# A change to a kernel

A Trainium2 kernel in Tile. Each change is traced through the code before it is run; then its result is given, and at the end why.

## The inputs

From the reference program:

~~~python
kernel_name = 'mk_seq_preln_d1_jaxref_r4_29c9e0'
_drawn_inputs = setup_inputs
def setup_inputs(seed: int=0):
    np.random.seed(seed)
    _w = jnp.asarray
    def _L0_attn_setup():
        import jax, jax.numpy as jnp
        import numpy as np
        NUM_HEADS = 16
        def _l2_normalize_complex(z):
            n = jnp.sqrt(jnp.sum(jnp.abs(z) ** 2, axis=-1, keepdims=True))
            return z / n
        key = jax.random.key(seed)
        k1, k2, k3, k4 = jax.random.split(key, 4)
        B, S, D = (4, 1024, 512)
        scale = 1.0 / np.sqrt(D)
        return {'x': jax.random.normal(k1, (B, S, D), dtype=jnp.float32), 'W_q': jax.random.normal(k2, (D, D), dtype=jnp.float32) * scale, 'W_kv': jax.random.normal(k3, (D, D), dtype=jnp.float32) * scale, 'W_o': jax.random.normal(k4, (D, D), dtype=jnp.float32) * scale}
    _L0_attn_in = _L0_attn_setup()
    def _L0_ffn_setup():
        import jax, jax.numpy as jnp
        import numpy as np
        B, S, H, I = (1, 64, 512, 1536)
        def _quantized_matmul(x, w, scale):
            wq = w.astype(jnp.float8_e4m3fn).astype(x.dtype)
            y = jnp.einsum('bsi,io->bso', x, wq)
            return y * scale
        key = jax.random.key(seed)
        ks = jax.random.split(key, 7)
        return {'x': jax.random.normal(ks[0], (B, S, H), dtype=jnp.float32), 'gate_w': jax.random.normal(ks[1], (H, I), dtype=jnp.float32) * 0.02, 'up_w': jax.random.normal(ks[2], (H, I), dtype=jnp.float32) * 0.02, 'down_w': jax.random.normal(ks[3], (I, H), dtype=jnp.float32) * 0.02, 'gate_scale': jax.random.uniform(ks[4], (I,), dtype=jnp.float32, minval=0.5, maxval=1.5), 'up_scale': jax.random.uniform(ks[5], (I,), dtype=jnp.float32, minval=0.5, maxval=1.5), 'down_scale': jax.random.uniform(ks[6], (H,), dtype=jnp.float32, minval=0.5, maxval=1.5)}
    _L0_ffn_in = _L0_ffn_setup()
    _d = {'L0_attn_x': _L0_attn_in['x'], 'L0_attn_W_q': _L0_attn_in['W_q'], 'L0_attn_W_kv': _L0_attn_in['W_kv'], 'L0_attn_W_o': _L0_attn_in['W_o'], 'L0_ffn_gate_w': _L0_ffn_in['gate_w'], 'L0_ffn_up_w': _L0_ffn_in['up_w'], 'L0_ffn_down_w': _L0_ffn_in['down_w'], 'L0_ffn_gate_scale': _L0_ffn_in['gate_scale'], 'L0_ffn_up_scale': _L0_ffn_in['up_scale'], 'L0_ffn_down_scale': _L0_ffn_in['down_scale']}
    _x0 = _d['L0_attn_x']
    _d['L0_attn_x'] = jax.random.normal(jax.random.fold_in(jax.random.key(seed), 1), (4, 512, 512), dtype=_x0.dtype)
    del _x0
    return _d
def setup_inputs(seed=0):
    import zlib
    import numpy as np
    out = dict(_drawn_inputs(seed))
    spreads = {}
    factors = {}
    for name, (base, spread) in spreads.items():
        noise = np.random.default_rng([zlib.crc32(name.encode()), seed]).standard_normal(out[name].shape)
        drawn = base * np.exp(spread * noise) if base else spread * noise
        out[name] = jnp.asarray(drawn.astype(out[name].dtype))
    for name, factor in factors.items():
        out[name] = (out[name] * factor).astype(out[name].dtype)
    return out
~~~

## The kernel

This version passes the check below.

~~~python
from contextlib import ExitStack
import concourse.bass as bass
import concourse.tile as tile
from concourse import mybir
from concourse._compat import with_exitstack
F32 = mybir.dt.float32
I32 = mybir.dt.int32
F32R = mybir.dt.float32r
AF = mybir.ActivationFunctionType
ALU = mybir.AluOpType
AX = mybir.AxisListType
PSUM = bass.MemoryType.PSUM
P = 128
HD = 32
HK = HD // 2
EPS = 1e-5
E4M3_MIN_NORMAL = 2.0**-6
E4M3_OVERFLOW = 464.0
ROUNDER = 1.5 * 2.0**20
DOWN = 2.0**-40
HUGE = 2.0**127
@with_exitstack
def tile_fft_attention_then_fp8_ffn(
    ctx: ExitStack,
    tc: tile.TileContext,
    x: bass.AP,
    w_q: bass.AP,
    w_kv: bass.AP,
    w_oT: bass.AP,
    gate_w: bass.AP,
    up_w: bass.AP,
    down_w: bass.AP,
    gate_scale: bass.AP,
    up_scale: bass.AP,
    down_scale: bass.AP,
    tables: bass.AP,
    out: bass.AP,
):
    nc = tc.nc
    B, S, D = x.shape
    FF = gate_w.shape[1]
    H = D // HD
    KC = D // P
    MC = FF // P
    TC = S // P
    NB = FF // S
    ctx.enter_context(tc.manual_schedule())
    const = ctx.enter_context(tc.tile_pool(name="const", bufs=1))
    big = ctx.enter_context(tc.tile_pool(name="big", bufs=6))
    work = ctx.enter_context(tc.tile_pool(name="work", bufs=2))
    ps = ctx.enter_context(tc.tile_pool(name="ps", bufs=2, space=PSUM))
    dram = ctx.enter_context(tc.tile_pool(name="dram", bufs=1, space=bass.MemoryType.DRAM))
    chunks = [(b, c) for b in range(B) for c in range(TC)]
    N = len(chunks)
    tab = const.tile([P, 4, P], F32, name="tab")
    nc.sync.dma_start(tab[:, :2, :], tables[:, :2, :])
    fwd, ident, inv, tri = (tab[:, i, :] for i in range(4))
    xt = {}
    def load_x(i):
        b, c = chunks[i]
        t = work.tile([P, D], F32, tag="x", name=f"x_{b}_{c}", bufs=6)
        nc.sync.dma_start(t, x[b, c * P : (c + 1) * P, :])
        xt[i] = t
    def big_tile(name, dtype=F32):
        return big.tile([P, KC, D], dtype, tag="big", name=name)
    raw = []
    for i, w in enumerate((w_q, w_kv, w_oT)):
        t = big_tile(f"raw{i}")
        for j in range(KC):
            nc.sync.dma_start(t[:, j, :], w[j * P : (j + 1) * P, :])
            if (i, j) == (0, 1):
                load_x(0)
        raw.append(t)
        if i == 0:
            load_x(1)
        elif i == 1:
            nc.sync.dma_start(tab[:, 2:, :], tables[:, 2:, :])
            load_x(2)
    gus = const.tile([P, 2, MC], F32, name="gus")
    dsc = const.tile([P, D], F32, name="dsc")
    nc.scalar.dma_start(gus[:, 0, :], gate_scale)
    nc.scalar.dma_start(gus[:, 1, :], up_scale)
    nc.scalar.dma_start(dsc, down_scale.partition_broadcast(P))
    over = const.tile([P, 1], F32, name="over")
    nc.gpsimd.memset(over, -E4M3_OVERFLOW * DOWN * HUGE)
    table = const.tile([P, 1], F32, name="table")
    nc.gpsimd.memset(table, 0.0)
    nc.scalar.activation(table, table, AF.Silu)
    nhalf = const.tile([P, H], F32, name="nhalf")
    nc.gpsimd.memset(nhalf, -0.5)
    tri_r = const.tile([P, P], F32R, name="tri_r")
    wg = const.tile([P, KC, FF], F32R, name="wg")
    wu = const.tile([P, KC, FF], F32R, name="wu")
    wd = const.tile([P, MC, D], F32R, name="wd")
    y_all = dram.tile([B, TC, P, D], F32, name="y_all")
    wq = big_tile("wq")
    wkv = big_tile("wkv")
    wo = big_tile("wo")
    def fold_in(w, r):
        pw = [ps.tile([P, D], F32, tag="acc", name=f"pw{i}", bufs=4) for i in range(KC)]
        for j in range(KC):
            for i in range(KC):
                nc.tensor.matmul(
                    pw[i][:, j * P : (j + 1) * P],
                    lhsT=r[:, j, i * P : (i + 1) * P],
                    rhs=fwd,
                    start=True,
                    stop=True,
                )
        for i in range(KC):
            (nc.scalar.copy, nc.vector.tensor_copy)[i % 2](w[:, i, :], pw[i])
    def fold_out(w, r):
        for j in range(KC):
            pw = ps.tile([P, D], F32, tag="acc", name="pw", bufs=4)
            nc.tensor.matmul(pw, lhsT=inv, rhs=r[:, j, :], start=True, stop=True)
            nc.scalar.copy(w[:, j, :], pw)
    U1 = 12
    QN = 1024
    QH = QN // D
    units = []
    for n in range(NB):
        for dst, src in ((wg, gate_w), (wu, up_w), (wd, down_w)):
            for k in range(0, KC, QH):
                if src is down_w:
                    to = dst[:, n * KC + k : n * KC + k + QH, :]
                else:
                    to = dst[:, k : k + QH, n * D : (n + 1) * D]
                units.append((to, src, n, k))
    staged = {}
    quant = {}
    def load_unit(u):
        _, src, n, k = units[u]
        if k == 0:
            t = big_tile("rawf")
            if src is down_w:
                rows = src[n * KC * P : (n + 1) * KC * P, :]
            else:
                rows = src[:, n * D : (n + 1) * D]
            nc.sync.dma_start(t, rows.rearrange("(k p) n -> p k n", p=P))
            staged[u] = staged[u + 1] = t
    def quant_abs(u):
        if u >= len(units):
            return
        k = units[u][3]
        w = staged[u][:, k : k + QH, :]
        a = work.tile([P, QH, D], F32, tag="qa", name=f"qa_{u}")
        nc.scalar.activation(a, w, AF.Abs, scale=DOWN)
        quant[u] = (w, a)
    def quant_step(u):
        if u not in quant:
            return
        w, a = quant[u]
        m = work.tile([P, QH, D], F32, tag="qm", name=f"qm_{u}", bufs=1)
        nc.vector.tensor_scalar(
            m.bitcast(I32), a.bitcast(I32), 0x7F800000, None, ALU.bitwise_and
        )
        if u < U1:
            nc.scalar.activation(a, a, AF.Identity, scale=HUGE, bias=over)
        else:
            nc.gpsimd.tensor_scalar(a, a, -E4M3_OVERFLOW * DOWN, HUGE, ALU.add, ALU.mult)
        quant[u] = (w, a, m)
    def quant_floor(u):
        if u in quant:
            _, a, m = quant[u]
            nc.vector.scalar_tensor_tensor(m, a, E4M3_MIN_NORMAL * DOWN, m, ALU.max, ALU.max)
    def quant_round(u, part=None):
        if u in quant:
            w, a, m = quant[u]
            if part != 1:
                nc.vector.scalar_tensor_tensor(a, m, ROUNDER / DOWN, w, ALU.mult, ALU.add)
            if part != 0:
                nc.vector.scalar_tensor_tensor(
                    units[u][0], m, -ROUNDER / DOWN, a, ALU.mult, ALU.add
                )
    def stats(src, name):
        st = work.tile([P, 6], F32, tag="st6", name=f"st_{name}", bufs=3)
        nc.vector.bn_stats(st, src)
        mv = work.tile([P, 2], F32, tag="mv", name=f"mv_{name}", bufs=5)
        nc.vector.bn_aggr(mv, st)
        rstd = work.tile([P, 1], F32, tag="rstd", name=f"rstd_{name}", bufs=5)
        nc.vector.tensor_scalar(rstd, mv[:, 1:2], EPS, None, ALU.add)
        nc.gpsimd.tensor_tensor(rstd, rstd, nhalf[:, 0:1], ALU.pow)
        return mv, rstd
    def normed(src, mv_rstd, name):
        mv, rstd = mv_rstd
        xn = work.tile([P, D], F32, tag="xn", name=f"xn_{name}", bufs=3)
        nc.vector.tensor_scalar(xn, src, mv[:, 0:1], rstd, ALU.subtract, ALU.mult)
        return xn
    def transpose(src, name):
        pt = ps.tile([P, KC, P], F32, tag="tp", name=f"pt_{name}")
        for k in range(KC):
            nc.tensor.transpose(pt[:, k, :], src[:, k * P : (k + 1) * P], ident)
        return pt
    def heads(t):
        return t.rearrange("p (h f) -> p h f", f=HD)
    st_x, xns, xnTs, pqs, sss, rns, qns, kns, carries, cums, qvs, qvTs, pos = (
        {} for _ in range(13)
    )
    def nm(i):
        return "%d_%d" % chunks[i]
    def x_stats(i):
        st_x[i] = stats(xt[i], f"a{nm(i)}")
    def x_norm(i):
        xns[i] = normed(xt[i], st_x.pop(i), f"a{nm(i)}")
    def x_transpose(i):
        pt = transpose(xns.pop(i), f"a{nm(i)}")
        xnTs[i] = work.tile([P, KC, P], F32, tag="T", name=f"xnT_{nm(i)}", bufs=3)
        nc.scalar.copy(xnTs[i], pt)
    def spectrum(i, j):
        if j == 1:
            pqs[i] = {}
        pq = ps.tile([P, D], F32, tag="acc", name=f"pq{j}_{nm(i)}", bufs=4)
        w = (wq, wkv)[j]
        for k in range(KC):
            nc.tensor.matmul(
                pq, lhsT=xnTs[i][:, k, :], rhs=w[:, k, :], start=k == 0, stop=k == KC - 1
            )
        pqs[i][j] = pq
    def squares(i, j):
        sq = work.tile([P, D], F32, tag="tmp", name=f"sq{j}_{nm(i)}")
        nc.scalar.activation(sq, pqs[i][j], AF.Square)
        ss = work.tile([P, H], F32, tag=f"ss{j}", name=f"ss{j}_{nm(i)}")
        nc.vector.tensor_reduce(ss, heads(sq), AX.X, ALU.add)
        sss[i, j] = ss
    def norms(i, j):
        rns[i, j] = work.tile([P, H], F32, tag=f"rn{j}", name=f"rn{j}_{nm(i)}")
        nc.gpsimd.tensor_tensor(rns[i, j], sss.pop((i, j)), nhalf, ALU.pow)
    def scaled(i, j, t):
        nc.vector.tensor_tensor(
            heads(t),
            heads(pqs[i][j]),
            rns[i, j].unsqueeze(2).to_broadcast([P, H, HD]),
            ALU.mult,
        )
    def k_scaled(i):
        kn = work.tile([P, D], F32, tag="kn", name=f"kn_{nm(i)}")
        scaled(i, 1, kn)
        if i in carries:
            row = carries.pop(i)
            nc.vector.tensor_tensor(kn[:1, :], kn[:1, :], row, ALU.add)
        kh = work.tile([P, D], F32R, tag="kh", name=f"kh_{nm(i)}", bufs=3)
        kl = work.tile([P, D], F32R, tag="kl", name=f"kl_{nm(i)}", bufs=3)
        nc.scalar.copy(kh, kn)
        kns[i] = (kn, kh, kl)
    def k_low(i):
        kn, kh, kl = kns[i]
        nc.vector.tensor_tensor(kl, kn, kh.bitcast(F32), ALU.subtract)
    def q_scaled(i):
        qns[i] = work.tile([P, D], F32, tag="qn", name=f"qn_{nm(i)}")
        scaled(i, 0, qns[i])
    def running(i):
        cum = ps.tile([P, D], F32, tag="b", name=f"cum_{nm(i)}")
        for n, v in enumerate(kns[i][1:]):
            nc.tensor.matmul(cum, lhsT=tri_r, rhs=v, start=n == 0, stop=n == 1)
        cums[i] = cum
    def carry(i):
        if chunks[i][1] + 1 < TC:
            end = work.tile([P, D], F32, tag="end", name=f"end_{nm(i)}")
            nc.scalar.copy(end[P - 32 :, :], cums[i][P - 32 :, :])
            row = work.tile([1, D], F32, tag="row", name=f"row_{nm(i)}")
            nc.scalar.dma_start(row, end[P - 1 :, :])
            carries[i + 1] = row
    def products(i):
        qn, cum = qns.pop(i), cums.pop(i)
        qv = work.tile([P, D], F32, tag="qv", name=f"qv_{nm(i)}")
        cross = work.tile([P, D], F32, tag="cross", name=f"cross_{nm(i)}", bufs=1)
        qh, ch, xh = heads(qn), heads(cum), heads(cross)
        nc.vector.tensor_tensor(qv, qn, cum, ALU.mult)
        nc.vector.tensor_tensor(xh[:, :, :HK], qh[:, :, :HK], ch[:, :, HK:], ALU.mult)
        nc.vector.tensor_tensor(xh[:, :, HK:], qh[:, :, HK:], ch[:, :, :HK], ALU.mult)
        qvs[i] = (qv, cross)
    def combined(i):
        qv, cross = qvs[i]
        vh, xh = heads(qv), heads(cross)
        nc.gpsimd.tensor_tensor(
            vh[:, :, 1:HK], vh[:, :, 1:HK], vh[:, :, HK + 1 :], ALU.subtract
        )
        nc.gpsimd.tensor_tensor(
            vh[:, :, HK + 1 :], xh[:, :, 1:HK], xh[:, :, HK + 1 :], ALU.add
        )
    def v_transpose(i):
        pt = transpose(qvs.pop(i)[0], f"v{nm(i)}")
        qvTs[i] = work.tile([P, KC, P], F32, tag="T", name=f"qvT_{nm(i)}", bufs=3)
        nc.scalar.copy(qvTs[i], pt)
    def project(i):
        po = ps.tile([P, D], F32, tag="b", name=f"po_{nm(i)}")
        qvT = qvTs.pop(i)
        for k in range(KC):
            nc.tensor.matmul(
                po, lhsT=qvT[:, k, :], rhs=wo[:, k, :], start=k == 0, stop=k == KC - 1
            )
        pos[i] = po
    def finish(i):
        b, c = chunks[i]
        y = xt.pop(i)
        nc.vector.tensor_tensor(y, pos.pop(i), y, ALU.add)
        nc.sync.dma_start(y_all[b, c], y)
    ys, yhs, yls, st_y = {}, {}, {}, {}
    def load_y(b):
        ys[b] = big_tile(f"ys_{b}")
        nc.sync.dma_start(ys[b], y_all[b].rearrange("c p d -> p c d"))
    def y_stats(b, c):
        st_y[b, c] = stats(ys[b][:, c, :], f"f{b}_{c}")
    def y_norm(b, c):
        if c == 0:
            yhs[b] = big_tile(f"yh_{b}", F32R)
            yls[b] = big_tile(f"yl_{b}", F32R)
        xns["y", b, c] = normed(ys[b][:, c, :], st_y.pop((b, c)), f"f{b}_{c}")
    def y_transpose(b, c):
        pt = transpose(xns.pop(("y", b, c)), f"f{b}_{c}")
        s = slice(c * P, (c + 1) * P)
        hi, lo = yhs[b][:, :, s], yls[b][:, :, s]
        nc.scalar.copy(hi, pt)
        nc.vector.tensor_tensor(lo, pt, hi.bitcast(F32), ALU.subtract)
    def ffn(b, on_pe, between, behind):
        yh, yl = yhs.pop(b), yls.pop(b)
        y = ys.pop(b)
        fused = {}
        pd = []
        for m in range(MC + 1):
            if m < MC:
                pgu = []
                for j, w in enumerate((wg, wu)):
                    p = ps.tile([P, S], F32, tag="b", name=f"gu{j}_{b}_{m}")
                    for k in range(KC):
                        for v in (yh, yl):
                            nc.tensor.matmul(
                                p,
                                lhsT=w[:, k, m * P : (m + 1) * P],
                                rhs=v[:, k, :],
                                start=k == 0 and v is yh,
                                stop=k == KC - 1 and v is yl,
                            )
                    pgu.append(p)
                    if j == 0:
                        on_pe(m, 0)
                g = work.tile([P, S], F32, tag="tmp", name=f"g_{b}_{m}")
                nc.scalar.activation(g, pgu[0], AF.Silu, scale=gus[:, 0, m : m + 1])
                f = work.tile([P, S], F32, tag="qn", name=f"f_{b}_{m}")
                nc.vector.scalar_tensor_tensor(
                    f, pgu[1], gus[:, 1, m : m + 1], g, ALU.mult, ALU.mult
                )
                fh = work.tile([P, S], F32R, tag="kh", name=f"fh_{b}_{m}", bufs=3)
                fl = work.tile([P, S], F32R, tag="kl", name=f"fl_{b}_{m}", bufs=3)
                nc.scalar.copy(fh, f)
                between(m)
                nc.vector.tensor_tensor(fl, f, fh.bitcast(F32), ALU.subtract)
                fused[m] = (fh, fl)
                on_pe(m, 1)
            last = b == B - 1
            if last and m == MC - 2:
                ready = []
            elif last and m == MC - 1:
                ready = [m - 2]
            elif last and m == MC:
                ready = [m - 2, m - 1]
            else:
                ready = [m - 1] if m > 0 else []
            for c in range(TC if ready else 0):
                if m == 1:
                    pd.append(ps.tile([P, D], F32, tag="acc", name=f"pd_{b}_{c}", bufs=4))
                for n in ready:
                    for v in fused[n]:
                        nc.tensor.matmul(
                            pd[c],
                            lhsT=v[:, c * P : (c + 1) * P],
                            rhs=wd[:, n, :],
                            start=n == 0 and v is fused[n][0],
                            stop=n == MC - 1 and v is fused[n][1],
                        )
            if m < MC:
                behind(m)
        for c in range(TC):
            o = work.tile([P, D], F32, tag="x", name=f"o_{b}_{c}", bufs=6)
            nc.vector.tensor_tensor(o, pd[c], dsc, ALU.mult)
            add = nc.vector if b == B - 1 and c % 2 else nc.gpsimd
            add.tensor_tensor(o, o, y[:, c, :], ALU.add)
            nc.sync.dma_start(out[b, c * P : (c + 1) * P, :], o)
    def pair(n):
        return range(2 * n, 2 * n + 2) if 0 <= n < TC // 2 else ()
    def at(f, i, *more):
        if 0 <= i < N:
            f(i, *more)
    x_stats(0)
    x_norm(0)
    fold_in(wq, raw[0])
    x_transpose(0)
    x_stats(1)
    x_norm(1)
    x_stats(2)
    fold_in(wkv, raw[1])
    nc.vector.tensor_copy(tri_r, tri)
    turn = [0] + list(range(2, U1 + 1))
    for i in range(N):
        u = turn.index(i) if i in turn else None
        at(spectrum, i, 1)
        if i == 0:
            load_unit(0)
            fold_out(wo, raw[2])
            squares(0, 1)
            quant_abs(0)
        if i == N - 6:
            load_y(0)
        at(finish, i - 3)
        at(load_x, i + 3)
        at(k_scaled, i - 1)
        if u:
            quant_step(u)
        at(k_low, i - 1)
        if i == 1:
            quant_floor(0)
            quant_round(0)
        at(x_norm, i + 2)
        if i > 0:
            squares(i, 1)
        at(norms, i, 1)
        at(x_transpose, i + 1)
        if i != 2:
            at(v_transpose, i - 2)
        for c in pair(i - (N - 4)):
            y_stats(0, c)
        at(q_scaled, i - 1)
        at(spectrum, i, 0)
        if i == 2:
            v_transpose(0)
        if u:
            quant_floor(u)
        squares(i, 0)
        for c in pair(i - (N - 2)):
            y_transpose(0, c)
        at(running, i - 1)
        at(carry, i - 1)
        for c in pair(i - (N - 3)):
            y_norm(0, c)
        at(products, i - 1)
        at(combined, i - 1)
        if u == 0:
            quant_step(0)
        norms(i, 0)
        at(x_stats, i + 3)
        if u:
            quant_round(u)
        if i + 1 in turn:
            u = turn.index(i + 1)
            load_unit(u)
            quant_abs(u)
        at(project, i - 2)
    for u in range(U1, len(units)):
        load_unit(u)
    finish(N - 3)
    k_scaled(N - 1)
    k_low(N - 1)
    q_scaled(N - 1)
    parts = []
    for u in range(U1, len(units)):
        parts += [(quant_step, u), (quant_floor, u), (quant_round, u, 0), (quant_round, u, 1)]
    def next_part():
        if parts:
            f, *of = parts.pop(0)
            if f is quant_step:
                quant_abs(of[0])
            f(*of)
    for b in range(B):
        def on_pe(m, part, b=b):
            if part == 0:
                if b == 0 and m < 2:
                    v_transpose(N - 2 + m)
                if b == 0 and m == 1:
                    finish(N - 2)
                return
            if b == 0 and m == 0:
                running(N - 1)
                products(N - 1)
                combined(N - 1)
                project(N - 2)
            if b + 1 < B and m >= MC - 2:
                for c in pair(m - (MC - 2)):
                    y_transpose(b + 1, c)
        def between(m, b=b):
            if b == 0 and m > 0:
                next_part()
        def behind(m, b=b):
            if b == 0:
                if m == 1:
                    project(N - 1)
                    finish(N - 1)
                for _ in range(2 if m > 0 else 1):
                    next_part()
            if b + 1 < B:
                if m == 4:
                    load_y(b + 1)
                for c in pair(m - (MC - 3)):
                    y_norm(b + 1, c)
                for c in pair(m - (MC - 4)):
                    y_stats(b + 1, c)
        ffn(b, on_pe, between, behind)
def _tables():
    import numpy as np
    n = np.arange(HD)[:, None]
    k = np.arange(1, HK)[None, :]
    a = 2.0 * np.pi * ((n * k) % HD) / HD
    one, alt = np.ones((HD, 1)), 1.0 - 2.0 * (n % 2)
    rt = 1.0 / np.sqrt(HD)
    fwd = np.concatenate([one * rt, np.cos(a) / 4, alt * rt, np.sin(a) / 4], axis=1)
    inv = np.concatenate([one, np.cos(a), alt, np.sin(a)], axis=1) / HD
    t = np.zeros((P, 4, P), np.float32)
    t[:, 0] = np.kron(np.eye(P // HD), fwd)
    t[:, 1] = np.eye(P)
    t[:, 2] = np.kron(np.eye(P // HD), inv)
    t[:, 3] = np.triu(np.ones((P, P)))
    return t
def kernel(**inputs):
    import numpy as np
    import concourse.bacc as bacc
    from concourse.bass_utils import run_bass_kernel_spmd
    def chunked(v):
        return np.ascontiguousarray(np.asarray(v).reshape(-1, P).T)
    given = {k: np.asarray(v) for k, v in inputs.items()}
    sent = {
        "x": given["L0_attn_x"],
        "w_q": given["L0_attn_W_q"],
        "w_kv": given["L0_attn_W_kv"],
        "w_oT": given["L0_attn_W_o"].T,
        "gate_w": given["L0_ffn_gate_w"],
        "up_w": given["L0_ffn_up_w"],
        "down_w": given["L0_ffn_down_w"],
        "gate_scale": chunked(given["L0_ffn_gate_scale"]),
        "up_scale": chunked(given["L0_ffn_up_scale"]),
        "down_scale": given["L0_ffn_down_scale"],
        "tables": _tables(),
    }
    nc = bacc.Bacc("TRN2", target_bir_lowering=False, num_devices=1)
    arrays, args = {}, []
    for name, a in sent.items():
        a = np.ascontiguousarray(a)
        arrays[f"in_{name}"] = a
        args.append(
            nc.dram_tensor(f"in_{name}", a.shape, mybir.dt.from_np(a.dtype), kind="ExternalInput").ap()
        )
    args.append(nc.dram_tensor("out_0", given["L0_attn_x"].shape, F32, kind="ExternalOutput").ap())
    with tile.TileContext(nc) as tc:
        tile_fft_attention_then_fp8_ffn(tc, *args)
    r = run_bass_kernel_spmd(nc, [arrays], core_ids=[0])
    return r.results[0]["out_0"]
~~~

## The check

Each version is built for the chip and then run in the instruction-level simulator with its race detector on. The run must end, and the outputs must be finite and agree with the reference within bounds. A version can fail by a data race, a semaphore race, a deadlock, NaN or inf, wrong values, a read of memory that it has not written, or a refusal by the build. The simulator fills memory that was never written with NaN and refuses most reads of bytes that still belong to an earlier tile. Tile gives a tile its slot at its first write; tiles of one tag take their slots in the order in which the code first writes them, while other ready work may be reordered; a deadlock over slots is found when the kernel is built. The race detector takes semaphore waits and drains, with what follows from them, as order. Queue order serves between TensorE's matmuls and transposes, except in the row-tile case below; on another engine it does not order a compute instruction's write after an earlier compute instruction's read, whatever the distance. It also counts as data races, when nothing orders them, two engines on one PSUM bank and 32-partition quadrant, reads included; two matmuls from different row tiles of one tiling mode into one bank and quadrant; and two Pool instructions in which different Q7 cores both read or both write the same 16 partitions, the cores being counted from each operand's start partition. A wait on an engine's compute instruction covers its earlier compute instructions. Most reads of SBUF or PSUM bytes last written under another tensor's name are refused, padding included.

## Change 1, to the kernel above

~~~diff
--- before.py
+++ after.py
@@ -24,6 +24,7 @@
     ctx: ExitStack,
     tc: tile.TileContext,
     x: bass.AP,
+    xT: bass.AP,
     w_q: bass.AP,
     w_kv: bass.AP,
     w_oT: bass.AP,
@@ -55,7 +56,10 @@
     tab = const.tile([P, 4, P], F32, name="tab")
     nc.sync.dma_start(tab[:, :2, :], tables[:, :2, :])
     fwd, ident, inv, tri = (tab[:, i, :] for i in range(4))
-    xt = {}
+    xt, xTs = {}, {}
+    def load_xT(i):
+        xTs[i] = work.tile([P, KC, P], F32, tag="xT", name=f"xT_{i}", bufs=4)
+        nc.sync.dma_start(xTs[i], xT[i])
     def load_x(i):
         b, c = chunks[i]
         t = work.tile([P, D], F32, tag="x", name=f"x_{b}_{c}", bufs=6)
@@ -64,18 +68,18 @@
     def big_tile(name, dtype=F32):
         return big.tile([P, KC, D], dtype, tag="big", name=name)
     raw = []
-    for i, w in enumerate((w_q, w_kv, w_oT)):
+    for i, w in enumerate((w_kv, w_q, w_oT)):
         t = big_tile(f"raw{i}")
         for j in range(KC):
             nc.sync.dma_start(t[:, j, :], w[j * P : (j + 1) * P, :])
-            if (i, j) == (0, 1):
-                load_x(0)
+            if (i, j) == (0, 0):
+                nc.sync.dma_start(tab, tables)
         raw.append(t)
-        if i == 0:
-            load_x(1)
-        elif i == 1:
-            nc.sync.dma_start(tab[:, 2:, :], tables[:, 2:, :])
-            load_x(2)
+        if i < 2:
+            load_xT(i)
+            load_x(i)
+    load_xT(2)
+    load_x(2)
     gus = const.tile([P, 2, MC], F32, name="gus")
     dsc = const.tile([P, D], F32, name="dsc")
     nc.scalar.dma_start(gus[:, 0, :], gate_scale)
@@ -93,11 +97,19 @@
     wu = const.tile([P, KC, FF], F32R, name="wu")
     wd = const.tile([P, MC, D], F32R, name="wd")
     y_all = dram.tile([B, TC, P, D], F32, name="y_all")
+    wkv = big_tile("wkv")
     wq = big_tile("wq")
-    wkv = big_tile("wkv")
     wo = big_tile("wo")
+    def centered(r, j):
+        t = r[:, j, :]
+        st = work.tile([P, 6], F32, tag="st6", name=f"st_w{j}", bufs=3)
+        nc.vector.bn_stats(st, t)
+        mv = work.tile([P, 2], F32, tag="mv", name=f"mv_w{j}", bufs=8)
+        nc.vector.bn_aggr(mv, st)
+        nc.vector.tensor_scalar(t, t, mv[:, 0:1], None, ALU.subtract)
     def fold_in(w, r):
-        pw = [ps.tile([P, D], F32, tag="acc", name=f"pw{i}", bufs=4) for i in range(KC)]
+        pw = [ps.tile([P, D], F32, tag="acc", name=f"pw{i}", bufs=4) for i in range(KC - 1)]
+        pw.append(ps.tile([P, D], F32, tag="b", name=f"pw{KC - 1}"))
         for j in range(KC):
             for i in range(KC):
                 nc.tensor.matmul(
@@ -175,9 +187,9 @@
     def stats(src, name):
         st = work.tile([P, 6], F32, tag="st6", name=f"st_{name}", bufs=3)
         nc.vector.bn_stats(st, src)
-        mv = work.tile([P, 2], F32, tag="mv", name=f"mv_{name}", bufs=5)
+        mv = work.tile([P, 2], F32, tag="mv", name=f"mv_{name}", bufs=8)
         nc.vector.bn_aggr(mv, st)
-        rstd = work.tile([P, 1], F32, tag="rstd", name=f"rstd_{name}", bufs=5)
+        rstd = work.tile([P, 1], F32, tag="rstd", name=f"rstd_{name}", bufs=8)
         nc.vector.tensor_scalar(rstd, mv[:, 1:2], EPS, None, ALU.add)
         nc.gpsimd.tensor_tensor(rstd, rstd, nhalf[:, 0:1], ALU.pow)
         return mv, rstd
@@ -193,19 +205,13 @@
         return pt
     def heads(t):
         return t.rearrange("p (h f) -> p h f", f=HD)
-    st_x, xns, xnTs, pqs, sss, rns, qns, kns, carries, cums, qvs, qvTs, pos = (
-        {} for _ in range(13)
+    st_x, xns, pqs, sss, rns, qns, kns, carries, cums, qvs, qvTs, pos = (
+        {} for _ in range(12)
     )
     def nm(i):
         return "%d_%d" % chunks[i]
     def x_stats(i):
         st_x[i] = stats(xt[i], f"a{nm(i)}")
-    def x_norm(i):
-        xns[i] = normed(xt[i], st_x.pop(i), f"a{nm(i)}")
-    def x_transpose(i):
-        pt = transpose(xns.pop(i), f"a{nm(i)}")
-        xnTs[i] = work.tile([P, KC, P], F32, tag="T", name=f"xnT_{nm(i)}", bufs=3)
-        nc.scalar.copy(xnTs[i], pt)
     def spectrum(i, j):
         if j == 1:
             pqs[i] = {}
@@ -213,12 +219,12 @@
         w = (wq, wkv)[j]
         for k in range(KC):
             nc.tensor.matmul(
-                pq, lhsT=xnTs[i][:, k, :], rhs=w[:, k, :], start=k == 0, stop=k == KC - 1
+                pq, lhsT=xTs[i][:, k, :], rhs=w[:, k, :], start=k == 0, stop=k == KC - 1
             )
         pqs[i][j] = pq
     def squares(i, j):
         sq = work.tile([P, D], F32, tag="tmp", name=f"sq{j}_{nm(i)}")
-        nc.scalar.activation(sq, pqs[i][j], AF.Square)
+        nc.scalar.activation(sq, pqs[i][j], AF.Square, scale=st_x[i][1])
         ss = work.tile([P, H], F32, tag=f"ss{j}", name=f"ss{j}_{nm(i)}")
         nc.vector.tensor_reduce(ss, heads(sq), AX.X, ALU.add)
         sss[i, j] = ss
@@ -226,10 +232,12 @@
         rns[i, j] = work.tile([P, H], F32, tag=f"rn{j}", name=f"rn{j}_{nm(i)}")
         nc.gpsimd.tensor_tensor(rns[i, j], sss.pop((i, j)), nhalf, ALU.pow)
     def scaled(i, j, t):
-        nc.vector.tensor_tensor(
+        nc.vector.scalar_tensor_tensor(
             heads(t),
             heads(pqs[i][j]),
+            st_x[i][1],
             rns[i, j].unsqueeze(2).to_broadcast([P, H, HD]),
+            ALU.mult,
             ALU.mult,
         )
     def k_scaled(i):
@@ -280,7 +288,7 @@
         )
     def v_transpose(i):
         pt = transpose(qvs.pop(i)[0], f"v{nm(i)}")
-        qvTs[i] = work.tile([P, KC, P], F32, tag="T", name=f"qvT_{nm(i)}", bufs=3)
+        qvTs[i] = work.tile([P, KC, P], F32, tag="qvT", name=f"qvT_{nm(i)}")
         nc.scalar.copy(qvTs[i], pt)
     def project(i):
         po = ps.tile([P, D], F32, tag="b", name=f"po_{nm(i)}")
@@ -381,14 +389,14 @@
     def at(f, i, *more):
         if 0 <= i < N:
             f(i, *more)
+    for j in range(KC):
+        centered(raw[0], j)
+    fold_in(wkv, raw[0])
     x_stats(0)
-    x_norm(0)
-    fold_in(wq, raw[0])
-    x_transpose(0)
+    for j in range(KC):
+        centered(raw[1], j)
     x_stats(1)
-    x_norm(1)
     x_stats(2)
-    fold_in(wkv, raw[1])
     nc.vector.tensor_copy(tri_r, tri)
     turn = [0] + list(range(2, U1 + 1))
     for i in range(N):
@@ -396,12 +404,13 @@
         at(spectrum, i, 1)
         if i == 0:
             load_unit(0)
-            fold_out(wo, raw[2])
             squares(0, 1)
+            fold_in(wq, raw[1])
             quant_abs(0)
         if i == N - 6:
             load_y(0)
         at(finish, i - 3)
+        at(load_xT, i + 3)
         at(load_x, i + 3)
         at(k_scaled, i - 1)
         if u:
@@ -410,17 +419,17 @@
         if i == 1:
             quant_floor(0)
             quant_round(0)
-        at(x_norm, i + 2)
         if i > 0:
             squares(i, 1)
         at(norms, i, 1)
-        at(x_transpose, i + 1)
         if i != 2:
             at(v_transpose, i - 2)
         for c in pair(i - (N - 4)):
             y_stats(0, c)
         at(q_scaled, i - 1)
         at(spectrum, i, 0)
+        if i == 0:
+            fold_out(wo, raw[2])
         if i == 2:
             v_transpose(0)
         if u:
@@ -513,11 +522,14 @@
     import numpy as np
     import concourse.bacc as bacc
     from concourse.bass_utils import run_bass_kernel_spmd
+    def turned(v):
+        return np.asarray(v).reshape(-1, P, v.shape[-1] // P, P).transpose(0, 3, 2, 1)
     def chunked(v):
         return np.ascontiguousarray(np.asarray(v).reshape(-1, P).T)
     given = {k: np.asarray(v) for k, v in inputs.items()}
     sent = {
         "x": given["L0_attn_x"],
+        "xT": turned(given["L0_attn_x"]),
         "w_q": given["L0_attn_W_q"],
         "w_kv": given["L0_attn_W_kv"],
         "w_oT": given["L0_attn_W_o"].T,
~~~

### Trace

**Step 1. The hunks in order.**
- Signature: `xT` goes in after `x`.
- Loads: new tag `xT` (4 × 2048 B), a second `tab` DMA, weight order now kv, q, oT.
- `centered`: in-place VectorE work on `raw`, using tags st6 and mv. `fold_in` puts its fourth PSUM tile under tag "b".
- `stats`: mv and rstd go from 5 to 8 bufs.
- `x_norm` and `x_transpose` go; `spectrum` reads `xTs`; `squares` and `scaled` take `st_x[i][1]`.
- Tag "T" becomes "qvT" with 2 bufs.
- Prologue and loop: `fold_in(wq)` moves behind `spectrum(0,1)`, `fold_out` behind `spectrum(0,0)`.
- Host: `turned`.

**Step 2. Is the centering on the right axis?** Subtracting a token's mean before the product equals subtracting each output's mean over the input dimension from the weights. `centered` takes the mean over the free axis of `r[:, j, :]`. In `fold_in`, `lhsT=r[:, j, i*P:(i+1)*P]` makes raw's columns the output partitions, and `w[:, i, :]` is later the `rhs` contracted in `spectrum`. So raw's free axis is the input dimension, and its partitions are head features contracted with `fwd`. The row mean over 512 columns is the wanted one, and all four j are centred before each fold.

**Step 3. Does rstd still enter once?** The token is the partition of `pq`, because `lhsT=xTs[i][:, k, :]` has tokens on its free axis. `squares` gives (rstd·pq)², so `ss` is unchanged. `scaled` computes (pq · rstd) · rn. The old value was the same product. For K and Q both, the algebra holds, and the centred products stay in fp32.

**Step 4. Host layout.** `reshape(-1, 128, 4, 128).transpose(0,3,2,1)` gives element [i, p, k, s] = x[token 128·i+s, 128·k+p]. `chunks` runs b outer, c inner with TC=4, so chunk i is rows 128·i onward and N=16. `xT[i]` is [128,4,128], the tile's shape. `sent` inserts "xT" second, matching the signature.

**Step 5. The doubled `tab` load.** `tab[:, :2, :]` is loaded, then `nc.sync.dma_start(tab, tables)` rewrites it with the same bytes. Can the two DMAs race? Both write one tile, so the write-after-write dependency is tracked and gets a semaphore. `fwd`, `inv` and `tri` are first read after the second is issued in code order.

**Step 6. Slots of "big" (6).** First writes: raw0, raw1, raw2, wkv (prologue fold), rawf from `load_unit(0)`, wq at i=0. That is six. wo is seventh, and needs raw0, whose last reader is `fold_in(wkv)` in the prologue. rawf for u=2 at the end of i=2 takes raw1 or raw2, both done in i=0. No cycle.

**Step 7. PSUM.** Tags: acc 4, b 2, tp 2, eight banks as before. `fold_in(wkv)` takes three acc and one b. `spectrum(0,1)` takes the fourth acc, held until `k_scaled(0)` at i=1. `fold_in(wq)` reuses three freed acc and a b. `pq0` then takes one freed by the wq copies. In `fold_out` two acc stay live (pq1, pq0), so four `pw` tiles share the two others, each freed by `nc.scalar.copy`. Would a strict ring block here? Slots come from a free pool, so a held pq1 does not stop the others. On the ScalarE queue the fold_out copies precede `squares(0,0)` and, apart from wo's slot (step 6), depend only on their own matmuls, `inv` and raw[2]. At i=1 `spectrum(1,1)` needs one free acc, and two are free. Tag b is empty of pw before `running(0)`.

**Step 8. xT slots (4).** Prologue loads 0, 1, 2; i=0 loads 3, filling the four. At i=1 `load_xT(4)` needs xT_0, last read by `spectrum(0,0)` in i=0. At i=12 `load_xT(15)` takes xT_11, last read in i=11. `load_x` still follows `finish(i-3)`: tiles i-2 to i+3, six.

**Step 9. rstd lifetimes (8).** rstd_i is written at trip i-3 and last read in `q_scaled(i)` at trip i+1. At i=12, `y_stats(0,0)` and (0,1) come before `q_scaled(11)`: live are x 11 to 15 plus two, seven. At i=13 before `q_scaled(12)`: x 12 to 15 is four, y is four, eight exactly. `y_norm(0,0..1)` frees two later in that trip. `q_scaled(15)` runs before `ffn`, where four y values suffice. mv is freed for x as soon as rstd's add has read it, and y holds four at most; the eight `mv_w` tiles are read once each.

**Step 10. qvT (2).** `v_transpose(i-2)` and `project(i-2)` fall in the same trip. The tail has v 14 at m=0, `project(14)` at m=0 part 1, v 15 at m=1, `project(15)` after it. At most one is live. The xn tag now serves y alone, two per pair.

**Step 11. SBUF in bytes per partition.** const: three FFN weights 73728, tab 2048, dsc 2048, tri_r 512, small ones about 224: 78560. big: 49152. work: x 12288, xT 8192, qa 8192, qm 4096, xn 6144, tmp 4096, kn 4096, kh and kl 12288, qn 4096, end 4096, row 4096, qv 4096, cross 2048, qvT 4096, ss and rn 512, st6, mv and rstd at 32 B each 608: 83040. Sum 210752 against 224 − 16 KiB = 212992. About 2.2 KiB is left, on the Trainium skill's SBUF size table, which gives the usable figure as approximate. It fits, with padding of small tiles as the one uncertainty.

**Step 12. Operand legality.** `scalar_tensor_tensor` in `scaled` has one PSUM tensor, one SBUF broadcast tensor and an SBUF [P,1] scalar; the PSUM page allows one PSUM tensor input and does not count pointer scalars. All start at partition 0. `AF.Square` with a pointer scale is within what the ScalarE page gives. `tensor_scalar(t, t, mv[:, 0:1], None, …)` works in place at equal addresses, after `bn_aggr`, which depends on `bn_stats` having read `t`.

**Step 13. Written before read.** `st_x[0]` to `[2]` come in the prologue, later ones three trips ahead. `wq` is folded before `spectrum(0,0)`, and `wo` before `project(0)` at i=2. No removed dictionary name is still used.

**Step 14. Weighing.** No fault was met. The riskiest new access is the long-lived rstd, which fills all eight slots at trip 13; `bufs=8` closes it, with `y_norm` and `q_scaled` releasing in queue order. The thin space margin is the remaining doubt. The forecast is a pass.

Verdict before the run: it passes the check (chance of passing: 87 in 100).

### Result

The version passed the check.

## Why change 1 passed

A near version deadlocked:

~~~text
DeadlockException: Deadlock detected!
Tile rstd_f0_1_1168 (needed by I-1169, InstTensorScalarPtr from kernel.py::193) is waiting for a slot of tag 'rstd' of pool 'work' (bufs=5); all of that tag's slots are held by rstd_a2_3_872, rstd_a3_0_951, rstd_a3_1_1031, rstd_a3_2_1111, rstd_f0_0_1161.
If the tiles on a line above must be live at the same time, raise bufs= for their tag or give some of them another tag.
  line 553, in kernel: with tile.TileContext(nc) as tc:
~~~

From that version to this one:

~~~diff
--- before.py
+++ after.py
@@ -105,5 +105,5 @@
         st = work.tile([P, 6], F32, tag="st6", name=f"st_w{j}", bufs=3)
         nc.vector.bn_stats(st, t)
-        mv = work.tile([P, 2], F32, tag="mv", name=f"mv_w{j}", bufs=5)
+        mv = work.tile([P, 2], F32, tag="mv", name=f"mv_w{j}", bufs=8)
         nc.vector.bn_aggr(mv, st)
         nc.vector.tensor_scalar(t, t, mv[:, 0:1], None, ALU.subtract)
@@ -188,7 +188,7 @@
         st = work.tile([P, 6], F32, tag="st6", name=f"st_{name}", bufs=3)
         nc.vector.bn_stats(st, src)
-        mv = work.tile([P, 2], F32, tag="mv", name=f"mv_{name}", bufs=5)
+        mv = work.tile([P, 2], F32, tag="mv", name=f"mv_{name}", bufs=8)
         nc.vector.bn_aggr(mv, st)
-        rstd = work.tile([P, 1], F32, tag="rstd", name=f"rstd_{name}", bufs=5)
+        rstd = work.tile([P, 1], F32, tag="rstd", name=f"rstd_{name}", bufs=8)
         nc.vector.tensor_scalar(rstd, mv[:, 1:2], EPS, None, ALU.add)
         nc.gpsimd.tensor_tensor(rstd, rstd, nhalf[:, 0:1], ALU.pow)
~~~

The place most likely to break is the lifetime of `rstd`. In the old kernel its last reader was `x_norm(i + 2)`, two trips before chunk i+2's own trip. Now `squares` and `scaled` read `st_x[i][1]`, so it lives from `x_stats(i + 3)` until `q_scaled(i - 1)`: chunk i's tile is written in trip i-3 and last read in trip i+1.

The near version had `bufs=5`. Its message lists rstd_a2_3, a3_0, a3_1, a3_2 and f0_0, which are chunks 11 to 14 plus the first y tile, with f0_1 waiting. That is trip 12: `y_stats(0, c)` stands before `at(q_scaled, i - 1)`, the release of chunk 11. The wait therefore blocks its own release; that VectorE order closes the cycle is likely, as the message names only the slots.

Trip 12 needs six. Trip 13 needs more: chunks 12 to 15 and four y tiles, eight, before `q_scaled(12)`. `bufs=8` just covers it. The rule, which follows from the message's advice, is that tiles of one tag that must live together cannot exceed its `bufs`. Seven was not run. The failure message concerns rstd alone; why mv was raised too is not shown.

On a chip. No chip run of this version is shown, and a pass in the simulator leaves that open.

The trace in hindsight. The forecast was right. Step 9 decided it, counting eight live rstd tiles at trip 13, closed by `bufs=8`. One count there is false: for i=12, "live are x 11 to 15 plus two, seven". `x_stats(i + 3)` runs after `q_scaled(11)` in that trip, so chunk 15 has no tile yet; the count is chunks 11 to 14 plus two, six, as the near version's five holders and one waiter confirm. The peak of eight stands. Step 11's sum recounts to 210752, and the build's acceptance settles its doubt over padding.

To carry over. When a change defers a per-chunk statistic's last use, recount its tag's live tiles at every place that writes it, including other phases sharing the tag, against `bufs`, in code order before the releasing reader.
